# Graph network: normalisation, edge sums, edge attention, node MLPs

A Trainium2 kernel in raw Bass, and a series of changes to it. Each change is traced through the code, then its result is given.

After a setup block the kernel runs as a series of blocks, each a node phase or an edge phase over `steps` steps of four 128-row tiles. `pipeline` staggers the stages of every engine by a lag, and most buffers are rings of depth four or two, so most waits ask for this step's count or for the count R steps back. Pool gathers rows with indirect DMAs and scatters results, into two sum tables with add and into four max tables without. SP loads and stores, PE multiplies into PSUM, and the scalar and vector engines do most of the rest. Semaphores order the engines; `block()` resets Pool's DMA state, clears the scope's semaphores and passes an all-engine barrier before each block.

## The inputs

The reference program's inputs, by name, type and shape:

~~~text
x: float32 [50000, 128]
src: int32 [50000]
dst: int32 [50000]
edge_attr_128: float32 [50000, 128]
edge_attr_64: float32 [50000, 64]
edge_weight: float32 [50000]
L0_gnn_weights: float32 [8, 128, 128]
L1_gnn_W1: float32 [256, 256]
L1_gnn_b1: float32 [256]
L1_gnn_W2: float32 [256, 128]
L1_gnn_b2: float32 [128]
L1_gnn_ln_gamma: float32 [128]
L1_gnn_ln_beta: float32 [128]
L2_gnn_W_proj_w: float32 [128, 192]
L2_gnn_W_proj_b: float32 [128]
L2_gnn_attn_vec: float32 [4, 32]
L2_gnn_W_out_w: float32 [128, 128]
L2_gnn_W_out_b: float32 [128]
L2_gnn_ln_gamma: float32 [128]
L2_gnn_ln_beta: float32 [128]
L3_gnn_W1_l: float32 [128, 256]
L3_gnn_b1: float32 [256]
L3_gnn_W1_r: float32 [128, 256]
L3_gnn_W2_l: float32 [256, 128]
L3_gnn_b2: float32 [128]
L3_gnn_W2_r: float32 [256, 128]
~~~

## The kernel

This version passes the check below. Parts that the changes do not touch are left out, as marked.

~~~python
from contextlib import ExitStack
import numpy as np
import concourse.bass as bass
from concourse import mybir
P = 128
T = 4
R = 4
EPS = 1e-5
TABLES = 2
HEADS = 4
FAR = 1e30
F32 = mybir.dt.float32
I32 = mybir.dt.int32
U32 = mybir.dt.uint32
ALU = mybir.AluOpType
ACT = mybir.ActivationFunctionType
AX = mybir.AxisListType
class Step:
    def __init__(self, i, b):
        self.i, self.b = i, b
        self.static = isinstance(i, int)
        self.n = i * R + b
    def ring(self, depth=R):
        return self.b % depth
    def count(self, per_step=1, back=0):
        return self.i * (R * per_step) + (self.b + 1 - back) * per_step
    def landed(self, per_step=1, back=0):
        return self.i * per_step + ((self.b - back) // R + 1) * per_step
    def tiles(self, width=1):
        return bass.ds(self.i * (R * T * width) + self.b * T * width, T * width)
def wait(eng, sem, value):
    if not (isinstance(value, int) and value <= 0):
        eng.wait_ge(sem, value)
def wait_apart(eng, sem, value, passed):
    wait(eng, sem, value)
    if not isinstance(value, int):
        eng.sem_inc(passed, 1)
def pipeline(eng, steps, stages):
    stages = sorted(stages, key=lambda stage: -stage[0])
    most = max(lag for lag, _ in stages)
    first = most + R
    rounds = max((steps - first) // R, 0)
    def slot(i, u):
        for lag, emit in stages:
            if not isinstance(i, int) or 0 <= u - lag < steps:
                emit(Step(i, u - lag))
# ... lines 47 to 54 left out
class Scope:
    def __init__(self, nc, ctx, name):
        self.nc, self.ctx, self.name, self.all_sems = nc, ctx, name, []
    def sb(self, name, shape, dt=F32):
        return self.ctx.enter_context(self.nc.sbuf_tensor(f"{self.name}_{name}", shape, dt))
    def ps(self, name, shape):
        return self.ctx.enter_context(self.nc.psum_tensor(f"{self.name}_{name}", shape, F32))
    def sem(self, name):
        self.all_sems.append(self.ctx.enter_context(self.nc.semaphore(f"{self.name}_{name}")))
        return self.all_sems[-1]
    def sems(self, name, n=R):
        return [self.sem(f"{name}{k}") for k in range(n)]
    def block(self):
        self.nc.gpsimd.dma_reset()
        for sem in self.all_sems:
            self.nc.gpsimd.sem_clear(sem)
        self.nc.all_engine_barrier()
        return self.ctx.enter_context(self.nc.Block())
def rows(table):
    return table.rearrange("(p c) d -> p c d", p=P)
def table_rows(table, C):
    return rows(table[0:P * C, :])
def all_landed(eng, sems, steps, per_step):
    for k, sem in enumerate(sems):
        n = len(range(k, steps, R))
        if n:
            eng.wait_ge(sem, n * per_step)
def setup(nc, g, C):
    with ExitStack() as ctx:
        s = Scope(nc, ctx, "setup")
        Z = 2048
# ... lines 86 to 89 left out
        for table in g["tables"]:
            W = table.shape[1]
# ... lines 92 to 101 left out
        def _(sp):
            for out, in_ in loads:
                sp.dma_start(out, in_).then_inc(loaded, 16)
            sp.wait_ge(loaded, 16 * len(loads))
        @block.scalar
        def _(act):
            act.wait_ge(filled, 1)
            for out, in_ in fills:
                act.dma_start(out, in_).then_inc(zeroed, 16)
            act.wait_ge(zeroed, 16 * len(fills))
        @block.gpsimd
        def _(pool):
            pool.memset(g["ident"][:, :], 0.0).then_inc(made, 1)
            pool.memset(g["before"][:, :], 1.0).then_inc(made, 1)
            pool.memset(g["ones"][:, :], 1.0)
            pool.memset(g["minus_half"][:, :], -0.5)
            pool.iota(g["spare_i"][:, :], [[0, 1]], base=P * C, channel_multiplier=1).then_inc(spare_ready, 1)
            pool.wait_ge(made, 2)
            pool.affine_select(out=g["ident"][:, :], in_=g["ident"][:, :], compare_op=ALU.not_equal,
                               fill=1.0, base=0, pattern=[[-1, P]], channel_multiplier=1)
            pool.affine_select(out=g["before"][:, :], in_=g["before"][:, :], compare_op=ALU.is_gt,
                               fill=0.0, base=0, pattern=[[-1, P]], channel_multiplier=1)
        @block.vector
        def _(dve):
            dve.memset(zeros[:, :], 0.0).then_inc(filled, 1)
            dve.wait_ge(loaded, 16 * len(loads))
            dve.wait_ge(spare_ready, 1)
            dve.tensor_copy(g["src_f"][:, :], g["src_i"][:, :])
            dve.tensor_copy(g["dst_f"][:, :], g["dst_i"][:, :])
            dve.tensor_copy(g["spare_f"][:, :], g["spare_i"][:, :]).then_inc(chain, 1)
            dve.wait_ge(chain, 1)
            for key in ("src", "dst"):
                dve.tensor_scalar(g[key + "_spare"][:, :], g[key + "_f"][:, :], -1.0, g["spare_f"][:, 0:1],
                                  ALU.mult, ALU.add)
def edge_sum(nc, g, C, name, tables, by, gather=None, load=None, weighted=False, first=False, extra=None):
    steps = C // T
    X = {None: 0, "ones": 1, "exp": HEADS}[extra]
    W = D = P
    W = D + X
    with ExitStack() as ctx:
# ... lines 142 to 163 left out
        def messages_ready(eng, st):
            if weighted or extra == "exp":
                wait(eng, weighed, st.count())
            else:
                wait(eng, gathered[st.ring()], st.landed(moved))
        @block.sync
        def _(sp):
            def load_messages(st):
                wait(sp, summed, st.count(back=R))
                sp.dma_start(messages[:, st.ring()], rows(load)[:, st.tiles(), :]).then_inc(gathered[st.ring()], 16)
            if load is not None:
                pipeline(sp, steps, [(1, load_messages)])
        @block.scalar
        def _(act):
            def stage(st):
# ... lines 179 to 185 left out
                if gather:
                    wait(act, gathered[r], st.landed(moved, back=R))
                    act.activation(gather_idx[:, r, :], gather[1][:, st.tiles()], ACT.Copy)
                if not first:
                    for k in range(TABLES):
                        wait(act, added[k], st.count(16 * T // TABLES, back=R))
                    act.activation(target[:, r, :], g[by + "_target"][:, st.tiles()], ACT.Copy)
                if weighted:
                    act.activation(factor[:, r, :], g["weight"][:, st.tiles()], ACT.Copy)
                if extra == "exp":
                    act.activation(more[:, r].rearrange("p t h -> p (t h)"), g["exps"][:, st.tiles(HEADS)], ACT.Copy)
                act.activation(ids[:, r, :], g[by + "_f"][:, st.tiles()], ACT.Copy).then_inc(staged, 1)
            def weigh(st):
                r = st.ring()
                wait(act, gathered[r], st.landed(moved))
                for t in range(T):
                    last = act.activation(messages[:, r, t, :], messages[:, r, t, :], ACT.Copy,
                                          scale=factor[:, r, t:t + 1])
                last.then_inc(weighed, 1)
            def evacuate(st):
                wait(act, summed, st.count())
                for k in range(TABLES):
                    wait(act, added[k], st.count(16 * T // TABLES, back=R))
                act.activation(totals[:, st.ring()], sums[:, st.ring(2), :, 0:W], ACT.Copy).then_inc(totals_ready, 1)
            stages = [(0, stage), (3, evacuate)]
            if weighted:
                stages.append((2, weigh))
            pipeline(act, steps, stages)
        @block.gpsimd
        def _(pool):
            def gather_tile(t):
                def emit(st):
                    r = st.ring()
                    if t == 0:
                        wait(pool, summed, st.count(back=R))
                        wait_apart(pool, staged, st.count(), g["passed"])
                    pool.indirect_dma_start(
                        out=messages[:, r, t, :], out_offset=None, in_=gather[0],
                        in_offset=bass.IndirectOffsetOnAxis(gather_idx[:, r, t:t + 1], 0),
                    ).then_inc(gathered[r], 16)
                return emit
            def add_tile(t):
                def emit(st):
                    r, k = st.ring(), t % TABLES
                    if t == 0:
                        wait(pool, totals_ready, st.count())
                        wait(pool, target_ready if first else staged, st.count())
                    wait_apart(pool, added[k], st.count(16 * T // TABLES, back=1) + 16 * (t // TABLES), g["passed"])
                    pool.indirect_dma_start(
                        out=tables[k], out_offset=bass.IndirectOffsetOnAxis(target[:, r, t:t + 1], 0),
                        in_=totals[:, r, t, :], in_offset=None, compute_op=ALU.add,
                    ).then_inc(added[k], 16)
                return emit
            stages = []
            for t in range(T):
                stages.append((4, add_tile(t)))
            if gather:
                for t in range(T):
                    stages.append((1, gather_tile(t)))
            pipeline(pool, steps, stages)
            for k in range(TABLES):
                pool.wait_ge(added[k], steps * 16 * T // TABLES)
            if gather:
                all_landed(pool, gathered, steps, moved)
        @block.tensor
        def _(pe):
            def spread_ids(st):
                r, q = st.ring(), st.ring(2)
                wait(pe, staged, st.count())
                wait(pe, same_ready, st.count(back=2))
                for t in range(T):
                    last = pe.matmul(id_rows[:, q, t, :], ids[:, r, t:t + 1].to_broadcast([P, P]), g["ident"][:, :],
                                     start=True, stop=True)
                last.then_inc(id_rows_ready, 1)
            def sum_tiles(st):
# ... lines 261 to 263 left out
                if extra == "exp":
                    wait(pe, staged, st.count())
                wait(pe, totals_ready, st.count(back=2))
                for t in range(T):
# ... lines 268 to 274 left out
        def _(dve):
            def compare(st):
# ... lines 277 to 286 left out
                wait(dve, earlier_ready, st.count())
                dve.tensor_reduce(n_earlier[:, q, :], earlier[:, q], AX.X, ALU.add).then_inc(counted, 1)
                wait(dve, counted, st.count())
                dve.scalar_tensor_tensor(out=shift[:, q, :], in0=n_earlier[:, q, :], scalar=1.0,
# ... lines 291 to 293 left out
                for k in range(TABLES):
                    wait(dve, added[k], st.count(16 * T // TABLES, back=R))
                dve.tensor_tensor(target[:, r, :], shift[:, q, :], ids[:, r, :], ALU.add).then_inc(target_ready, 1)
                dve.tensor_tensor(g[by + "_target"][:, st.tiles()], shift[:, q, :], ids[:, r, :],
                                  ALU.add).then_inc(target_kept, 1)
            def scale_heads(st):
                r = st.ring()
                wait(dve, gathered[r], st.landed(moved))
                wait(dve, staged, st.count())
                view = messages[:, r].rearrange("p t (h d) -> p (t h) d", h=HEADS)
                dve.tensor_tensor(view, view,
# ... lines 305 to 312 left out
class NodePhase:
# ... lines 314 to 321 left out
    def at(self, engine, lag, emit):
        self.stages[engine].append((lag, emit))
    def load(self, name, dram, readers, width=P, lag=0):
        buf, landed = self.buf(name, (T, width)), self.s.sems(name + "_landed")
        def emit(eng):
            def run(st):
                for sem in readers:
                    wait(eng, sem, st.count(back=R))
                eng.dma_start(buf[:, st.ring()], rows(dram)[:, st.tiles(), :]).then_inc(landed[st.ring()], 16)
            return run
        self.at("sp", lag, emit)
# ... lines 333 to 337 left out
            def run(st):
                wait(eng, ready, st.count())
                eng.dma_start(rows(dram)[:, st.tiles(), :], buf[:, st.ring()]).then_inc(stored[st.ring()], 16)
# ... lines 341 to 343 left out
    def norm(self, lag, name, x, x_ready, out, func, out_free):
# ... lines 345 to 348 left out
        var_ready, rstd_ready = s.sem(name + "_var_ready"), s.sem(name + "_rstd_ready")
        offset_ready, normed = s.sem(name + "_offset_ready"), s.sem(name + "_normed")
        def statistics(dve):
            def run(st):
                r, q = st.ring(), st.ring(2)
                x_ready(dve, st)
                for t in range(T):
                    last = dve.bn_stats(stats[:, q, t, :], x[:, r, t, :])
                last.then_inc(stats_ready, 1)
                wait(dve, offset_ready, st.count(back=R))
                wait_apart(dve, stats_ready, st.count(), g["passed"])
                for t in range(T):
                    last = dve.bn_aggr(moments[:, r, t, :], stats[:, q, t, :])
                last.then_inc(moments_ready, 1)
            return run
        def power(pool):
            def run(st):
                r = st.ring()
                wait(pool, normed, st.count(back=R))
                wait_apart(pool, moments_ready, st.count(), g["passed"])
                pool.tensor_scalar(var[:, r, :], moments[:, r, :, 1], EPS, None, ALU.add).then_inc(var_ready, 1)
                wait(pool, var_ready, st.count())
                pool.tensor_tensor(rstd[:, r, :], var[:, r, :], g["minus_half"][:, 0:T], ALU.pow).then_inc(rstd_ready, 1)
            return run
        def shift(dve):
            def run(st):
                r = st.ring()
                wait(dve, rstd_ready, st.count())
                wait(dve, normed, st.count(back=R))
                dve.scalar_tensor_tensor(out=offset[:, r, :], in0=moments[:, r, :, 0], scalar=-1.0,
                                         in1=rstd[:, r, :], op0=ALU.mult, op1=ALU.mult).then_inc(offset_ready, 1)
            return run
        def apply(act):
            def run(st):
                r = st.ring()
                wait(act, offset_ready, st.count())
                wait(act, rstd_ready, st.count())
                out_free(act, st)
                for t in range(T):
                    last = act.activation(out[:, r, t, :], x[:, r, t, :], func, bias=offset[:, r, t:t + 1],
                                          scale=rstd[:, r, t:t + 1])
                last.then_inc(normed, 1)
# ... lines 391 to 396 left out
    def turn(self, lag, name, x, x_ready, psum, free, width=P):
        turned = self.s.sb(name + "_turned", [width, 2, T, P])
        in_psum, ready = self.s.sem(name + "_in_psum"), self.s.sem(name + "_turned_ready")
        def transpose(pe):
            def run(st):
                x_ready(pe, st)
                wait(pe, ready, st.count(back=1))
                for t in range(T):
                    last = pe.transpose(psum[0:width, t, :], x[:, st.ring(), t, :], self.g["ident"][:, :])
                last.then_inc(in_psum, 1)
            return run
        def copy(act):
            def run(st):
                wait(act, in_psum, st.count())
                wait(act, free, st.count(back=2))
                act.activation(turned[:, st.ring(2)], psum[0:width], ACT.Copy).then_inc(ready, 1)
            return run
        self.at("pe", lag, transpose)
# ... lines 415 to 422 left out
        def _(sp):
            pipeline(sp, steps, bound("sp", sp))
            for stored in stores:
                all_landed(sp, stored, steps, 16)
        @block.scalar
        def _(act):
            pipeline(act, steps, bound("act", act))
        @block.gpsimd
        def _(pool):
            pipeline(pool, steps, bound("pool", pool))
        @block.vector
        def _(dve):
            pipeline(dve, steps, bound("dve", dve))
        if stages["pe"]:
            @block.tensor
            def _(pe):
                pipeline(pe, steps, bound("pe", pe))
def landed_wait(*rings):
    def run(eng, st):
        for ring in rings:
            wait(eng, ring[st.ring()], st.landed(16))
    return run
def ready_wait(*sems):
    def run(eng, st):
        for sem in sems:
            wait(eng, sem, st.count())
    return run
def stored_wait(*rings):
    def run(eng, st):
        for ring in rings:
            wait(eng, ring[st.ring()], st.landed(16, back=R))
    return run
def over(vector):
    return vector[:, :].unsqueeze(1).to_broadcast([P, T, P])
def node_norm(nc, g, C):
    with ExitStack() as ctx:
# ... lines 459 to 465 left out
        n.run()
def add_tables(n, lag, a, b, landed, name):
    ready = n.s.sem(name + "_ready")
    def emit(dve):
        def run(st):
            landed_wait(*landed)(dve, st)
            dve.tensor_tensor(a[:, st.ring()], a[:, st.ring()], b[:, st.ring()], ALU.add).then_inc(ready, 1)
        return run
# ... lines 474 to 491 left out
            def run(st):
                q = st.ring(2)
                wait(pe, turned_ready, st.count())
                wait(pe, x1_ready, st.count(back=2))
                for t in range(T):
                    last = pe.matmul(op[:, q, t, :], turned[:, q, t, :], g["w_rel"][:, :], start=True, stop=True)
                last.then_inc(product, 1)
            return run
        def residual(dve):
            def run(st):
                r = st.ring()
                wait(dve, product, st.count())
                landed_wait(x_l)(dve, st)
                wait(dve, h_ready, st.count(back=R))
                wait(dve, xh_ready, st.count(back=R))
                dve.scalar_tensor_tensor(out=x1[:, r], in0=op[:, st.ring(2)], scalar=0.0, in1=x[:, r],
                                         op0=ALU.max, op1=ALU.add).then_inc(x1_ready, 1)
# ... lines 509 to 517 left out
            def run(st):
                r = st.ring()
                wait(pool, h_ready, st.count())
                wait(pool, x1_ready, st.count())
                stored_wait(xhs)(pool, st)
                pool.tensor_tensor(xh[:, r], x1[:, r], h[:, r], ALU.add).then_inc(xh_ready, 1)
# ... lines 524 to 530 left out
def node_mlp(nc, g, C):
    with ExitStack() as ctx:
# ... lines 533 to 555 left out
            def run(st):
                r = st.ring()
                landed_wait(x_l)(pool, st)
                wait(pool, x2_ready, st.count(back=R))
                pool.tensor_tensor(base[:, r], x[:, r], over(g["beta_mlp"]), ALU.add).then_inc(base_ready, 1)
            return run
        def hidden(pe):
            def run(st):
                q = st.ring(2)
                wait(pe, hT_ready, st.count())
                wait(pe, aT_ready, st.count())
                wait(pe, hid_ready, st.count(back=1))
                for m in range(2):
                    for k, turned in enumerate((hT, aT)):
                        last = pe.matmul(hid_ps[:, m, :], g["w1_mlp"][:, k, m * P:(m + 1) * P],
                                         turned[:, q].rearrange("p t n -> p (t n)"), start=(k == 0), stop=(k == 1))
                last.then_inc(hid_product, 1)
            return run
        def silu(act):
            def run(st):
                wait(act, hid_product, st.count())
                wait(act, out_product, st.count(back=2))
                for m in range(2):
                    last = act.activation(hid[:, st.ring(2), m, :], hid_ps[:, m, :], ACT.Silu, bias=g["b1_mlp"][:, m:m + 1])
                last.then_inc(hid_ready, 1)
            return run
        def output(pe):
            def run(st):
                q = st.ring(2)
                wait(pe, hid_ready, st.count())
                wait(pe, z_ready, st.count(back=1))
                for t in range(T):
                    for m in range(2):
                        last = pe.matmul(op[:, t, :], hid[:, q, m, t * P:(t + 1) * P], g["w2_mlp"][:, m, :],
                                         start=(m == 0), stop=(m == 1))
                last.then_inc(out_product, 1)
            return run
        def bias(dve):
            def run(st):
                wait(dve, out_product, st.count())
                wait(dve, zn_ready, st.count(back=R))
                dve.tensor_tensor(z[:, st.ring()], op[:, :, :], over(g["b2_mlp"]), ALU.add).then_inc(z_ready, 1)
            return run
        n.at("pool", 6, skip)
# ... lines 600 to 605 left out
        def join(dve):
            def run(st):
                r = st.ring()
                wait(dve, zn_ready, st.count())
                dve.tensor_tensor(zn[:, r], zn[:, r], over(g["gamma_mlp"]), ALU.mult).then_inc(scaled, 1)
                wait(dve, scaled, st.count())
                wait(dve, base_ready, st.count())
                stored_wait(x2s)(dve, st)
                wait(dve, h2_ready, st.count(back=R))
                dve.tensor_tensor(x2[:, r], zn[:, r], base[:, r], ALU.add).then_inc(x2_ready, 1)
            return run
        n.at("dve", 7, join)
# ... lines 618 to 623 left out
            def run(st):
                wait(pe, h2T_ready, st.count())
                wait(pe, y_ready, st.count(back=1))
                for t in range(T):
                    last = pe.matmul(yp[:, t, :], h2T[:, st.ring(2), t, :], g["w_node"][:, :], start=True, stop=True)
                last.then_inc(y_product, 1)
            return run
        def project_bias(dve):
            def run(st):
                wait(dve, y_product, st.count())
                stored_wait(ys)(dve, st)
                dve.tensor_tensor(y[:, st.ring()], yp[:, :, :], over(g["b_proj"]), ALU.add).then_inc(y_ready, 1)
            return run
        n.at("pe", 10, project)
# ... lines 638 to 642 left out
def edge_project(nc, g, C):
    steps, D, EF = C // T, P, g["edge_attr_64"].shape[1]
    with ExitStack() as ctx:
# ... lines 646 to 655 left out
        def _(sp):
            def load(st):
                wait(sp, in_psum, st.count(back=R))
                sp.dma_start(attr[:, st.ring()], rows(g["edge_attr_64"])[:, st.tiles(), :]).then_inc(loaded[st.ring()], 16)
            def store(st):
                wait(sp, xp_ready, st.count())
                sp.dma_start(rows(g["xp"])[:, st.tiles(), :], xp[:, st.ring()]).then_inc(stored[st.ring()], 16)
            pipeline(sp, steps, [(0, load), (4, store)])
            all_landed(sp, stored, steps, 16)
        @block.gpsimd
        def _(pool):
            def gather(st):
                r = st.ring()
                wait(pool, xp_ready, st.count(back=R))
                wait_apart(pool, staged, st.count(), g["passed"])
                for t in range(T):
                    pool.indirect_dma_start(
                        out=y[:, r, t, :], out_offset=None, in_=g["y2"],
                        in_offset=bass.IndirectOffsetOnAxis(idx[:, r, t:t + 1], 0)).then_inc(gathered[r], 16)
            pipeline(pool, steps, [(1, gather)])
            all_landed(pool, gathered, steps, 16 * T)
        @block.scalar
        def _(act):
            def stage(st):
                wait(act, gathered[st.ring()], st.landed(16 * T, back=R))
                act.activation(idx[:, st.ring(), :], g["src_i"][:, st.tiles()], ACT.Copy).then_inc(staged, 1)
            def copy(st):
                wait(act, in_psum, st.count())
                wait(act, product, st.count(back=2))
                act.activation(attrT[:, st.ring(2)], tp[:, st.ring(2)], ACT.Copy).then_inc(turned, 1)
            pipeline(act, steps, [(0, stage), (1, copy)])
        @block.tensor
        def _(pe):
            def transpose(st):
                wait(pe, turned, st.count(back=2))
                wait_apart(pe, loaded[st.ring()], st.landed(16), g["passed"])
                for t in range(T):
                    last = pe.transpose(tp[:, st.ring(2), t, :], attr[:, st.ring(), t, :], g["ident"][:, :])
                last.then_inc(in_psum, 1)
            def multiply(st):
                q = st.ring(2)
                wait(pe, turned, st.count())
                wait(pe, xp_ready, st.count(back=2))
                for t in range(T):
                    last = pe.matmul(op[:, q, t, :], attrT[:, q, t, :], g["w_edge"][:, :], start=True, stop=True)
                last.then_inc(product, 1)
            pipeline(pe, steps, [(1, transpose), (2, multiply)])
        @block.vector
        def _(dve):
            def score(st):
                r, q = st.ring(), st.ring(2)
                wait(dve, product, st.count())
                wait(dve, gathered[r], st.landed(16 * T))
                wait(dve, stored[r], st.landed(16, back=R))
                dve.tensor_tensor(xp[:, r], op[:, q], y[:, r], ALU.add).then_inc(xp_ready, 1)
                wait(dve, xp_ready, st.count())
                dve.tensor_tensor(prod[:, q], xp[:, r], over(g["attn"]), ALU.mult).then_inc(prod_ready, 1)
# ... lines 713 to 718 left out
def edge_max(nc, g, C):
    steps = C // T
    H = HEADS
    with ExitStack() as ctx:
# ... lines 723 to 738 left out
        def _(sp):
# ... lines 740 to 743 left out
            sp.wait_ge(cleared, 32 * T)
            sp.wait_ge(written, steps * 16 * T)
            sp.dma_start(merged[:, :], flat[0]).then_inc(lots, 16)
            for k in range(1, T):
# ... lines 748 to 755 left out
        def _(act):
            def stage(st):
                q = st.ring(2)
                wait(act, written, st.count(16 * T, back=2))
                act.activation(ids[:, q, :], g["dst_f"][:, st.tiles()], ACT.Copy)
                act.activation(target[:, q, :], g["dst_target"][:, st.tiles()], ACT.Copy)
                act.activation(own[:, q, :], g["dst_i"][:, st.tiles()], ACT.Copy)
                act.activation(sc[:, q].rearrange("p t h -> p (t h)"), g["scores"][:, st.tiles(H)],
                               ACT.Copy).then_inc(staged, 1)
            pipeline(act, steps, [(0, stage)])
        @block.tensor
        def _(pe):
            def spread_rows(st):
                q = st.ring(2)
                wait(pe, staged, st.count())
                wait(pe, masked_ready, st.count(back=1))
                for t in range(T):
# ... lines 773 to 780 left out
        def _(dve):
            dve.memset(low[:, :], -FAR).then_inc(low_ready, 1)
            def tile_max(st):
# ... lines 784 to 787 left out
                wait(dve, same_ready, st.count())
                dve.tensor_scalar(away[:, q], away[:, q], -1.0, FAR, ALU.add, ALU.mult).then_inc(away_ready, 1)
                wait(dve, away_ready, st.count())
                for t in range(T):
# ... lines 792 to 797 left out
            def renew(st):
                q = st.ring(2)
                wait(dve, read, st.count(16 * T))
                wait(dve, best_ready, st.count())
                dve.tensor_tensor(new[:, q], seen[:, q], best[:, q], ALU.max).then_inc(renewed, 1)
            pipeline(dve, steps, [(2, tile_max), (3, renew)])
            for k in range(1, T):
                dve.wait_ge(lots, 16 * (k + 1))
                dve.tensor_tensor(merged[:, :], merged[:, :], lot[:, k % 2, :], ALU.max).then_inc(merging, 1)
                dve.wait_ge(merging, k)
        @block.gpsimd
        def _(pool):
            pool.wait_ge(cleared, 32 * T)
            def exchange(st):
                q = st.ring(2)
                wait(pool, staged, st.count())
                wait(pool, renewed, st.count(back=2))
                wait_apart(pool, written, st.count(16 * T, back=1), g["passed"])
                for t in range(T):
                    pool.indirect_dma_start(
                        out=seen[:, q, t, :], out_offset=None, in_=g["max_tables"][t],
                        in_offset=bass.IndirectOffsetOnAxis(own[:, q, t:t + 1], 0)).then_inc(read, 16)
                wait_apart(pool, renewed, st.count(), g["passed"])
                for t in range(T):
                    pool.indirect_dma_start(
                        out=g["max_tables"][t], out_offset=bass.IndirectOffsetOnAxis(target[:, q, t:t + 1], 0),
                        in_=new[:, q, t, :], in_offset=None).then_inc(written, 16)
            pipeline(pool, steps, [(3, exchange)])
            pool.wait_ge(read, steps * 16 * T)
            pool.wait_ge(written, steps * 16 * T)
def edge_exp(nc, g, C):
    steps, H = C // T, HEADS
    with ExitStack() as ctx:
        s = Scope(nc, ctx, "exp")
        own, seen = s.sb("own", [P, R, T], I32), s.sb("seen", [P, R, T * H])
        staged, fetched, differ, done = s.sem("staged"), s.sems("fetched"), s.sem("differ"), s.sem("done")
        block = s.block()
        @block.gpsimd
        def _(pool):
            def fetch(st):
                r = st.ring()
                wait(pool, differ, st.count(back=R))
                wait_apart(pool, staged, st.count(), g["passed"])
                for t in range(T):
                    pool.indirect_dma_start(
                        out=seen[:, r, t * H:(t + 1) * H], out_offset=None, in_=g["max_tables"][0],
                        in_offset=bass.IndirectOffsetOnAxis(own[:, r, t:t + 1], 0)).then_inc(fetched[r], 16)
            pipeline(pool, steps, [(1, fetch)])
            all_landed(pool, fetched, steps, 16 * T)
        @block.vector
        def _(dve):
            def subtract(st):
                r = st.ring()
                wait(dve, fetched[r], st.landed(16 * T))
                dve.tensor_tensor(g["exps"][:, st.tiles(H)], g["scores"][:, st.tiles(H)], seen[:, r, :],
                                  ALU.subtract).then_inc(differ, 1)
            pipeline(dve, steps, [(2, subtract)])
        @block.scalar
        def _(act):
            def stage(st):
                wait(act, fetched[st.ring()], st.landed(16 * T, back=R))
                act.activation(own[:, st.ring(), :], g["dst_i"][:, st.tiles()], ACT.Copy).then_inc(staged, 1)
            pipeline(act, steps, [(0, stage)])
            act.wait_ge(differ, steps)
            act.activation(g["exps"][:, :], g["exps"][:, :], ACT.Exp).then_inc(done, 1)
            act.wait_ge(done, 1)
def node_attn(nc, g, C):
    H = HEADS
    with ExitStack() as ctx:
        n = NodePhase(nc, ctx, g, C, "attn")
        s = n.s
        W = P + H
# ... lines 870 to 883 left out
        def divide(dve):
            def run(st):
# ... lines 886 to 899 left out
                landed_wait(h_l)(dve, st)
                dve.tensor_tensor(v[:, r], v[:, r], h[:, r], ALU.add).then_inc(v_ready, 1)
            return run
        n.at("dve", 1, divide)
# ... lines 904 to 906 left out
            def run(st):
                q = st.ring(2)
                wait(pe, vT_ready, st.count())
                wait(pe, biased, st.count(back=2))
                for t in range(T):
                    last = pe.matmul(op[:, q, t, :], vT[:, q, t, :], g["w_out"][:, :], start=True, stop=True)
                last.then_inc(product, 1)
            return run
        def bias_relu(dve):
            def run(st):
                r = st.ring()
                wait(dve, product, st.count())
                wait(dve, zn_ready, st.count(back=R))
                dve.tensor_tensor(z[:, r], op[:, st.ring(2)], over(g["b_out"]), ALU.add).then_inc(biased, 1)
                wait(dve, biased, st.count())
                dve.tensor_scalar(z[:, r], z[:, r], 0.0, None, ALU.max).then_inc(z_ready, 1)
# ... lines 923 to 927 left out
        def join(dve):
            def run(st):
                r = st.ring()
                wait(dve, zn_ready, st.count())
                dve.tensor_tensor(zn[:, r], zn[:, r], over(g["gamma_attn"]), ALU.mult).then_inc(scaled, 1)
                wait(dve, scaled, st.count())
                dve.tensor_tensor(zn[:, r], zn[:, r], over(g["beta_attn"]), ALU.add).then_inc(shifted, 1)
                wait(dve, shifted, st.count())
                landed_wait(x_l)(dve, st)
                stored_wait(x3s)(dve, st)
                wait(dve, h3_ready, st.count(back=R))
                dve.tensor_tensor(x3[:, r], zn[:, r], x[:, r], ALU.add).then_inc(x3_ready, 1)
            return run
        n.at("dve", 6, join)
# ... lines 942 to 946 left out
def node_sage(nc, g, C):
    with ExitStack() as ctx:
        n = NodePhase(nc, ctx, g, C, "sage")
        s = n.s
        W = P + 1
        a_readers, b_readers, x_readers, h_readers = [], [], [], []
        a, a_l = n.load("a", table_cols(g["agg_sage1"][0], C), a_readers, W)
        b, b_l = n.load("b", table_cols(g["agg_sage1"][1], C), b_readers, W)
        x, x_l = n.load("x", g["x3"], x_readers)
        h, h_l = n.load("h", g["h3"], h_readers)
        mean, g4, r4 = n.buf("mean"), n.buf("g4"), n.buf("r4")
        hid = s.sb("hid", [P, 2, 2, T * P])
        count = s.sb("count", [P, R, T])
        tp, tp2 = s.ps("tp", [P, T, P]), s.ps("tp2", [P, T, P])
        hid_ps, op = s.ps("hid_ps", [P, 2, T * P]), s.ps("op", [P, 2, T, P])
        count_ready, inv_ready, mean_ready = s.sem("count_ready"), s.sem("inv_ready"), s.sem("mean_ready")
        hid_product, hid_ready, out_product = s.sem("hid_product"), s.sem("hid_ready"), s.sem("out_product")
        g4_ready, base_ready, r4_ready = s.sem("g4_ready"), s.sem("base_ready"), s.sem("r4_ready")
        agg_ready = add_tables(n, 1, a, b, (a_l, b_l), "agg")
        b_readers.append(agg_ready)
        def average(dve):
            def run(st):
                r = st.ring()
                wait(dve, agg_ready, st.count())
# ... lines 971 to 984 left out
        def skip(pool):
            def run(st):
                landed_wait(x_l)(pool, st)
                stored_wait(r4s)(pool, st)
                pool.tensor_tensor(r4[:, st.ring()], x[:, st.ring()], over(g["b2_sage"]), ALU.add).then_inc(base_ready, 1)
            return run
        def hidden(pe):
            def run(st):
                q = st.ring(2)
                wait(pe, hT_ready, st.count())
                wait(pe, mT_ready, st.count())
                wait(pe, hid_ready, st.count(back=1))
                for m in range(2):
                    for k, turned in enumerate((mT, hT)):
                        last = pe.matmul(hid_ps[:, m, :], g["w1_sage"][:, k, m * P:(m + 1) * P],
                                         turned[:, q].rearrange("p t n -> p (t n)"), start=(k == 0), stop=(k == 1))
                last.then_inc(hid_product, 1)
            return run
        def relu(act):
            def run(st):
                wait(act, hid_product, st.count())
                wait(act, out_product, st.count(back=2))
                for m in range(2):
                    last = act.activation(hid[:, st.ring(2), m, :], hid_ps[:, m, :], ACT.Relu, bias=g["b1_sage"][:, m:m + 1])
                last.then_inc(hid_ready, 1)
            return run
        def output(pe):
            def run(st):
                q = st.ring(2)
                wait(pe, hid_ready, st.count())
                wait(pe, g4_ready, st.count(back=1))
                wait(pe, r4_ready, st.count(back=1))
                for t in range(T):
                    for half in range(2):
                        for m in range(2):
                            last = pe.matmul(op[:, half, t, :], hid[:, q, m, t * P:(t + 1) * P],
                                             g["w2_sage"][:, m, half * P:(half + 1) * P], start=(m == 0), stop=(m == 1))
                last.then_inc(out_product, 1)
            return run
        def split(dve):
            def run(st):
                r = st.ring()
                wait(dve, out_product, st.count())
                wait(dve, base_ready, st.count())
                dve.tensor_tensor(r4[:, r], r4[:, r], op[:, 1], ALU.add).then_inc(r4_ready, 1)
            return run
        def copy(act):
            def run(st):
                wait(act, out_product, st.count())
                stored_wait(g4s)(act, st)
                act.activation(g4[:, st.ring()], op[:, 0], ACT.Copy).then_inc(g4_ready, 1)
            return run
        n.at("pool", 2, skip)
        x_readers.append(base_ready)
        n.at("pe", 3, hidden)
        n.at("act", 3, relu)
        n.at("pe", 4, output)
        n.at("dve", 4, split)
        n.at("act", 4, copy)
        g4s = n.store(5, "g4", g4, g4_ready, g["g4"])
        r4s = n.store(5, "r4", r4, r4_ready, g["r4"])
        n.run()
def node_out(nc, g, C):
    with ExitStack() as ctx:
# ... lines 1049 to 1057 left out
        def stage(act):
            def run(st):
                wait(act, scaled, st.count(back=R))
                act.activation(inv[:, st.ring(), :], g["inv_count"][:, st.tiles()], ACT.Copy).then_inc(staged, 1)
            return run
        def scale(act):
            def run(st):
                r = st.ring()
                wait(act, agg_ready, st.count())
                wait(act, staged, st.count())
                stored_wait(ys)(act, st)
                for t in range(T):
                    last = act.activation(y[:, r, t, :], a[:, r, t, :], ACT.Copy, scale=inv[:, r, t:t + 1])
                last.then_inc(scaled, 1)
            return run
        def add(pool):
            def run(st):
                r = st.ring()
                wait(pool, scaled, st.count())
                landed_wait(x_l)(pool, st)
                pool.tensor_tensor(y[:, r], y[:, r], x[:, r], ALU.add).then_inc(y_ready, 1)
            return run
        n.at("act", 0, stage)
# ... lines 1081 to 1087 left out
def build(nc, g, C):
    N = P * C
    with ExitStack() as ctx:
        def sb(name, shape, dt=F32):
            g[name] = ctx.enter_context(nc.sbuf_tensor(name, shape, dt))
            return g[name]
        def dram(name, shape):
            return nc.dram_tensor(name, shape, F32, kind="Internal").ap()
# ... lines 1096 to 1123 left out
        E = g["edge_attr_64"].shape[1]
# ... lines 1125 to 1129 left out
        for k, half in enumerate(("l", "r")):
            loads.append((g["w1_sage"][:, k, :], g["L3_gnn_W1_" + half]))
            loads.append((g["w2_sage"][:, :, k * P:(k + 1) * P], g["L3_gnn_W2_" + half].rearrange("(k p) n -> p k n", p=P)))
        const("b1_sage", [P, 2], g["L3_b1"])
        for name, key in (("b2_mlp", "L1_gnn_b2"), ("gamma_mlp", "L1_gnn_ln_gamma"), ("beta_mlp", "L1_gnn_ln_beta"),
                          ("b_proj", "L2_gnn_W_proj_b"), ("attn", "L2_attn"), ("b_out", "L2_gnn_W_out_b"),
                          ("gamma_attn", "L2_gnn_ln_gamma"), ("beta_attn", "L2_gnn_ln_beta"), ("b2_sage", "L3_gnn_b2")):
            const(name, [P, P], g[key].rearrange("(o n) -> o n", o=1).to_broadcast([P, P]))
        g["loads"] = loads
        g["passed"] = ctx.enter_context(nc.semaphore("passed"))
        setup(nc, g, C)
        node_norm(nc, g, C)
        edge_sum(nc, g, C, "rel_sum", g["agg_rel"], "src", gather=(g["h0"], g["dst_i"]), weighted=True, first=True)
        node_rel(nc, g, C)
        edge_sum(nc, g, C, "mlp_sum", g["agg_mlp"], "dst", load=g["edge_attr_128"], first=True)
        node_mlp(nc, g, C)
        edge_project(nc, g, C)
        edge_max(nc, g, C)
        edge_exp(nc, g, C)
# ... lines 1149 to 1154 left out
def kernel(**inputs):
# ... lines 1156 to 1159 left out
    C = -(-(max(nodes, edges) + 1) // (P * T)) * T
    def padded(a, value=0):
        a = np.asarray(a)
        return np.concatenate([a, np.full((P * C - a.shape[0],) + a.shape[1:], value, a.dtype)])
# ... lines 1164 to 1183 left out
    g = {name: nc.dram_tensor(name, a.shape, mybir.dt.from_np(a.dtype), kind="ExternalInput").ap()
         for name, a in arrays.items()}
    g["out"] = nc.dram_tensor("out", (P * C, D), F32, kind="ExternalOutput").ap()
# ... lines 1187 to 1190 left out
~~~

## The check

Each version is built for the chip and then run in the instruction-level simulator with its race detector on. The run must end, and the outputs must be finite and agree with the reference within bounds. A version can fail by a data race (a PSUM bank conflict among them), a semaphore race, a deadlock, NaN or inf, wrong values, a read of memory that it has not written, or a refusal by the build. The simulator fills memory that was never written with NaN and refuses most reads of bytes that still belong to an earlier tile.

## Change 1, to the kernel above

~~~diff
--- before.py
+++ after.py
@@ -31,10 +31,6 @@
 def wait(eng, sem, value):
     if not (isinstance(value, int) and value <= 0):
         eng.wait_ge(sem, value)
-def wait_apart(eng, sem, value, passed):
-    wait(eng, sem, value)
-    if not isinstance(value, int):
-        eng.sem_inc(passed, 1)
 def pipeline(eng, steps, stages):
     stages = sorted(stages, key=lambda stage: -stage[0])
     most = max(lag for lag, _ in stages)
@@ -217,8 +213,8 @@
                 def emit(st):
                     r = st.ring()
                     if t == 0:
+                        wait(pool, staged, st.count())
                         wait(pool, summed, st.count(back=R))
-                        wait_apart(pool, staged, st.count(), g["passed"])
                     pool.indirect_dma_start(
                         out=messages[:, r, t, :], out_offset=None, in_=gather[0],
                         in_offset=bass.IndirectOffsetOnAxis(gather_idx[:, r, t:t + 1], 0),
@@ -230,7 +226,7 @@
                     if t == 0:
                         wait(pool, totals_ready, st.count())
                         wait(pool, target_ready if first else staged, st.count())
-                    wait_apart(pool, added[k], st.count(16 * T // TABLES, back=1) + 16 * (t // TABLES), g["passed"])
+                    wait(pool, added[k], st.count(16 * T // TABLES, back=1) + 16 * (t // TABLES))
                     pool.indirect_dma_start(
                         out=tables[k], out_offset=bass.IndirectOffsetOnAxis(target[:, r, t:t + 1], 0),
                         in_=totals[:, r, t, :], in_offset=None, compute_op=ALU.add,
@@ -355,8 +351,8 @@
                 for t in range(T):
                     last = dve.bn_stats(stats[:, q, t, :], x[:, r, t, :])
                 last.then_inc(stats_ready, 1)
+                wait(dve, stats_ready, st.count())
                 wait(dve, offset_ready, st.count(back=R))
-                wait_apart(dve, stats_ready, st.count(), g["passed"])
                 for t in range(T):
                     last = dve.bn_aggr(moments[:, r, t, :], stats[:, q, t, :])
                 last.then_inc(moments_ready, 1)
@@ -364,8 +360,8 @@
         def power(pool):
             def run(st):
                 r = st.ring()
+                wait(pool, moments_ready, st.count())
                 wait(pool, normed, st.count(back=R))
-                wait_apart(pool, moments_ready, st.count(), g["passed"])
                 pool.tensor_scalar(var[:, r, :], moments[:, r, :, 1], EPS, None, ALU.add).then_inc(var_ready, 1)
                 wait(pool, var_ready, st.count())
                 pool.tensor_tensor(rstd[:, r, :], var[:, r, :], g["minus_half"][:, 0:T], ALU.pow).then_inc(rstd_ready, 1)
@@ -666,8 +662,8 @@
         def _(pool):
             def gather(st):
                 r = st.ring()
+                wait(pool, staged, st.count())
                 wait(pool, xp_ready, st.count(back=R))
-                wait_apart(pool, staged, st.count(), g["passed"])
                 for t in range(T):
                     pool.indirect_dma_start(
                         out=y[:, r, t, :], out_offset=None, in_=g["y2"],
@@ -687,8 +683,8 @@
         @block.tensor
         def _(pe):
             def transpose(st):
+                wait(pe, loaded[st.ring()], st.landed(16))
                 wait(pe, turned, st.count(back=2))
-                wait_apart(pe, loaded[st.ring()], st.landed(16), g["passed"])
                 for t in range(T):
                     last = pe.transpose(tp[:, st.ring(2), t, :], attr[:, st.ring(), t, :], g["ident"][:, :])
                 last.then_inc(in_psum, 1)
@@ -811,20 +807,18 @@
             def exchange(st):
                 q = st.ring(2)
                 wait(pool, staged, st.count())
+                wait(pool, written, st.count(16 * T, back=1))
                 wait(pool, renewed, st.count(back=2))
-                wait_apart(pool, written, st.count(16 * T, back=1), g["passed"])
                 for t in range(T):
                     pool.indirect_dma_start(
                         out=seen[:, q, t, :], out_offset=None, in_=g["max_tables"][t],
                         in_offset=bass.IndirectOffsetOnAxis(own[:, q, t:t + 1], 0)).then_inc(read, 16)
-                wait_apart(pool, renewed, st.count(), g["passed"])
+                wait(pool, renewed, st.count())
                 for t in range(T):
                     pool.indirect_dma_start(
                         out=g["max_tables"][t], out_offset=bass.IndirectOffsetOnAxis(target[:, q, t:t + 1], 0),
                         in_=new[:, q, t, :], in_offset=None).then_inc(written, 16)
             pipeline(pool, steps, [(3, exchange)])
-            pool.wait_ge(read, steps * 16 * T)
-            pool.wait_ge(written, steps * 16 * T)
 def edge_exp(nc, g, C):
     steps, H = C // T, HEADS
     with ExitStack() as ctx:
@@ -836,8 +830,8 @@
         def _(pool):
             def fetch(st):
                 r = st.ring()
+                wait(pool, staged, st.count())
                 wait(pool, differ, st.count(back=R))
-                wait_apart(pool, staged, st.count(), g["passed"])
                 for t in range(T):
                     pool.indirect_dma_start(
                         out=seen[:, r, t * H:(t + 1) * H], out_offset=None, in_=g["max_tables"][0],
@@ -1136,7 +1130,6 @@
                           ("gamma_attn", "L2_gnn_ln_gamma"), ("beta_attn", "L2_gnn_ln_beta"), ("b2_sage", "L3_gnn_b2")):
             const(name, [P, P], g[key].rearrange("(o n) -> o n", o=1).to_broadcast([P, P]))
         g["loads"] = loads
-        g["passed"] = ctx.enter_context(nc.semaphore("passed"))
         setup(nc, g, C)
         node_norm(nc, g, C)
         edge_sum(nc, g, C, "rel_sum", g["agg_rel"], "src", gather=(g["h0"], g["dst_i"]), weighted=True, first=True)
~~~

The change removes `wait_apart` and the `passed` semaphore, reorders several pairs of waits, and drops the Pool engine's final waits on `read` and `written` in `edge_max`. Two things are to be checked: whether every indirect DMA counted by `read` and `written` is known to have completed before the next `dma_reset` and `sem_clear`, and whether plain `wait` calls hold back each instruction that followed `wait_apart`.

In `edge_max` a step adds 4 × 16 = 64 to `read` and 64 to `written`. `renew` runs `wait(dve, read, st.count(16 * T))`, which is `steps * 64` at the last step, and then increments `renewed`. `exchange` waits that `renewed` before its last scatters, so Pool itself has passed every gather. The scatters total `steps * 64`, and SP holds `sp.wait_ge(written, steps * 16 * T)`. The block's end joins the five engines before Pool reaches `dma_reset`; the `lots` and `merging` traffic, which outlives Pool's stream, relies on that join too. None of these DMAs is in flight at the clear.

`wait_apart` was `wait` plus, for a register value, `eng.sem_inc(passed, 1)`, and no printed line waits on `passed`. The `eng.wait_ge` calls stay in front of the same instructions on the same engines. The Trainium skill (page "DMA: Bandwidth & Descriptors") places a DMA's semaphore wait on the issuing sequencer, before dispatch. No instruction stood between the swapped waits, and counts only rise inside a block, so both hold when the next instruction starts.

Verdict: it passes the check.

Result: the version passed the check.

## Change 2, to the kernel above

~~~diff
--- before.py
+++ after.py
@@ -245,8 +245,6 @@
             pipeline(pool, steps, stages)
             for k in range(TABLES):
                 pool.wait_ge(added[k], steps * 16 * T // TABLES)
-            if gather:
-                all_landed(pool, gathered, steps, moved)
         @block.tensor
         def _(pe):
             def spread_ids(st):
@@ -355,8 +353,8 @@
                 for t in range(T):
                     last = dve.bn_stats(stats[:, q, t, :], x[:, r, t, :])
                 last.then_inc(stats_ready, 1)
+                wait(dve, stats_ready, st.count())
                 wait(dve, offset_ready, st.count(back=R))
-                wait_apart(dve, stats_ready, st.count(), g["passed"])
                 for t in range(T):
                     last = dve.bn_aggr(moments[:, r, t, :], stats[:, q, t, :])
                 last.then_inc(moments_ready, 1)
~~~

The change removes the Pool engine's closing `all_landed` on `gathered` in `edge_sum`, and in `statistics` puts a plain wait on `stats_ready` ahead of the one on `offset_ready`. Two things are to be checked: whether every gather counted by `gathered` is known to have completed before the next `dma_reset` and `sem_clear`, and whether `bn_aggr` still starts only after both `stats_ready` and `offset_ready` are satisfied.

The printed call with a `gather`, `rel_sum`, has `weighted=True`, so the scalar engine runs `(2, weigh)` and `(3, evacuate)`. `weigh` waits `gathered[r]` at `st.landed(moved)`, the full count on that ring slot through its step. In the scalar stream `weigh` of step n stands one slot before `evacuate` of step n, so `totals_ready` reaches n + 1 only after step n's gathers have landed. `add_tile` waits that count before step n's adds. Pool has thus passed the last gathers of all four slots before its closing `added[k]` waits. For the other forms, `scale_heads` or the last branch of `messages_ready` waits the same `gathered` count inside the block. No gather outlives it.

In `statistics` the fourth `bn_stats` increments `stats_ready`. The vector stream then waits it at n + 1 and `offset_ready` at n - 3, with `bn_aggr` behind both. No instruction stood between these waits before, so neither can starve the other, and counts only rise. `offset_ready` at n - 3 means `shift` has read `moments` of step n - 4, the slot being rewritten.

Verdict: it passes the check.

Result: the version passed the check.

## Change 3, to the kernel above

~~~diff
--- before.py
+++ after.py
@@ -673,7 +673,6 @@
                         out=y[:, r, t, :], out_offset=None, in_=g["y2"],
                         in_offset=bass.IndirectOffsetOnAxis(idx[:, r, t:t + 1], 0)).then_inc(gathered[r], 16)
             pipeline(pool, steps, [(1, gather)])
-            all_landed(pool, gathered, steps, 16 * T)
         @block.scalar
         def _(act):
             def stage(st):
@@ -687,8 +686,8 @@
         @block.tensor
         def _(pe):
             def transpose(st):
+                wait(pe, loaded[st.ring()], st.landed(16))
                 wait(pe, turned, st.count(back=2))
-                wait_apart(pe, loaded[st.ring()], st.landed(16), g["passed"])
                 for t in range(T):
                     last = pe.transpose(tp[:, st.ring(2), t, :], attr[:, st.ring(), t, :], g["ident"][:, :])
                 last.then_inc(in_psum, 1)
@@ -811,8 +810,8 @@
             def exchange(st):
                 q = st.ring(2)
                 wait(pool, staged, st.count())
+                wait(pool, written, st.count(16 * T, back=1))
                 wait(pool, renewed, st.count(back=2))
-                wait_apart(pool, written, st.count(16 * T, back=1), g["passed"])
                 for t in range(T):
                     pool.indirect_dma_start(
                         out=seen[:, q, t, :], out_offset=None, in_=g["max_tables"][t],
~~~

The change removes the Pool engine's closing `all_landed` on `gathered` in `edge_project`, and replaces `wait_apart` by reordered plain waits in `transpose` and for `written` in `exchange`. Two things are to be checked: whether every gather counted by `gathered` is known to have completed before the next `dma_reset` and `sem_clear`, and whether `exchange` gathers from `max_tables` only after the previous step's scatters have landed.

In `edge_project` a step adds 4 × 16 = 64 to `gathered[r]`. `score` waits `gathered[r]` at `st.landed(16 * T)`, which is 64 for every step so far on that slot, before it increments `xp_ready`. Pool's next gathers on the slot wait `xp_ready` four steps back, so nothing later can fill that count early. The last four steps cover the four slots, so the vector stream cannot finish with a gather in flight. The block's end joins the engines before Pool reaches `dma_reset`; SP alone closes `stored` on the same join. Every gather has landed by the clear.

`exchange` at step n waits `written` at `st.count(16 * T, back=1)`, which is n * 64. Only n steps of four scatters have been issued by then, 64 each, so the count means that all of them have landed. The plain wait stands in Pool's stream ahead of the gathers, and the `renewed` wait after it undoes nothing, since counts only rise. In `transpose`, PE likewise passes `loaded` and `turned` before its first `pe.transpose`.

Verdict: it passes the check.

Result: the version passed the check.

## Change 4, on top of change 1

~~~diff
--- before.py
+++ after.py
@@ -819,6 +819,8 @@
                         out=g["max_tables"][t], out_offset=bass.IndirectOffsetOnAxis(target[:, q, t:t + 1], 0),
                         in_=new[:, q, t, :], in_offset=None).then_inc(written, 16)
             pipeline(pool, steps, [(3, exchange)])
+            pool.wait_ge(read, steps * 16 * T)
+            pool.wait_ge(written, steps * 16 * T)
 def edge_exp(nc, g, C):
     steps, H = C // T, HEADS
     with ExitStack() as ctx:
@@ -952,7 +954,7 @@
         hid = s.sb("hid", [P, 2, 2, T * P])
         count = s.sb("count", [P, R, T])
         tp, tp2 = s.ps("tp", [P, T, P]), s.ps("tp2", [P, T, P])
-        hid_ps, op = s.ps("hid_ps", [P, 2, T * P]), s.ps("op", [P, 2, T, P])
+        hid_ps, op = s.ps("hid_ps", [P, 2, T * P]), s.ps("op", [P, T, 2 * P])
         count_ready, inv_ready, mean_ready = s.sem("count_ready"), s.sem("inv_ready"), s.sem("mean_ready")
         hid_product, hid_ready, out_product = s.sem("hid_product"), s.sem("hid_ready"), s.sem("out_product")
         g4_ready, base_ready, r4_ready = s.sem("g4_ready"), s.sem("base_ready"), s.sem("r4_ready")
@@ -1009,10 +1011,9 @@
                 wait(pe, g4_ready, st.count(back=1))
                 wait(pe, r4_ready, st.count(back=1))
                 for t in range(T):
-                    for half in range(2):
-                        for m in range(2):
-                            last = pe.matmul(op[:, half, t, :], hid[:, q, m, t * P:(t + 1) * P],
-                                             g["w2_sage"][:, m, half * P:(half + 1) * P], start=(m == 0), stop=(m == 1))
+                    for m in range(2):
+                        last = pe.matmul(op[:, t, :], hid[:, q, m, t * P:(t + 1) * P], g["w2_sage"][:, m, :],
+                                         start=(m == 0), stop=(m == 1))
                 last.then_inc(out_product, 1)
             return run
         def split(dve):
@@ -1020,13 +1021,13 @@
                 r = st.ring()
                 wait(dve, out_product, st.count())
                 wait(dve, base_ready, st.count())
-                dve.tensor_tensor(r4[:, r], r4[:, r], op[:, 1], ALU.add).then_inc(r4_ready, 1)
+                dve.tensor_tensor(r4[:, r], r4[:, r], op[:, :, P:2 * P], ALU.add).then_inc(r4_ready, 1)
             return run
         def copy(act):
             def run(st):
                 wait(act, out_product, st.count())
                 stored_wait(g4s)(act, st)
-                act.activation(g4[:, st.ring()], op[:, 0], ACT.Copy).then_inc(g4_ready, 1)
+                act.activation(g4[:, st.ring()], op[:, :, 0:P], ACT.Copy).then_inc(g4_ready, 1)
             return run
         n.at("pool", 2, skip)
         x_readers.append(base_ready)
~~~

The change restores the final waits on `read` and `written` in `edge_max`, and lays out `op` in `node_sage` as `[P, T, 2 * P]`, filled by 256-column matmuls. Two things are to be checked: whether `split` and `copy` can read `op` without touching one PSUM bank at once, and whether each accumulation over `m` stays in one bank and survives the later `start` matmuls there.

The new `op` is `[P, T, 2 * P]` in float32: 1024 bytes per tile, 4096 in all, on a bank boundary because `tp`, `tp2` and `hid_ps` take 2048, 2048 and 4096 bytes. Tiles 0 and 1 share one 2 KiB bank, tiles 2 and 3 the next. `copy` on the scalar engine reads `op[:, :, 0:P]`, and `split` on the vector engine reads `op[:, :, P:2 * P]`, so each touches both banks on all 128 partitions. Both run at lag 4. `copy` waits `out_product` and `g4s`; `split` waits `out_product` and `base_ready`, which comes from Pool. One `out_product` increment releases both, and nothing orders them. The Trainium skill (page "PSUM — Partial Sum Buffer") counts two engines reading one bank and quadrant as a collision, even at disjoint columns.

Each matmul writes 1024 bytes inside one bank. `m` is the inner loop, so a tile's sum is complete before the next `start`, which clears written-bits and not data. The accumulation holds. The restored `edge_max` waits ask for exactly the `steps * 64` issued. The reads of `op` are the data race.

Verdict: it fails with a data race.

Result: the version failed with a data race.

~~~text
PsumBankConflict: PSUM bank conflict (core 0): DVE READ(sage_op) and the earlier Activation READ(sage_op) both use PSUM bank 4, partitions 0-31, and nothing orders them: the earlier instruction is Activation instruction #5758 and engine DVE is only synchronized with Activation instructions through #5755. Two engines may not access one 2048-byte PSUM bank within the same 32-partition quadrant at the same time, reads included and whether or not their bytes overlap (here partitions 0-127 on Activation and 0-127 on DVE): the bank is one single-ported RAM per partition and the hardware does not arbitrate. On trn2 the NEFF runs to completion and NRT reports TRAINIUM_NC_ERROR_TYPE_PSUM_COLLISION (NRT_EXEC_COMPLETED_WITH_ERR, code 1004), a colliding read can return corrupted data and a colliding Activation or DVE write is mostly dropped; measured for every pairing of a PE write, an Activation read or write and a DVE read or write in one block, clean across quadrants and across banks. Order the two with a semaphore wait, or put them on different banks. (neuron-cc's scheduler fences such pairs, in a pass concourse does not run; Tile serializes the accesses to each PSUM bank.)
[cut]
~~~
